# A change to a kernel

A Trainium2 kernel in raw Bass. Each change is traced through the code before it is run; then its result is given, and at the end why.

## The inputs

From the reference program:

~~~python
kernel_name = 'mk_adj_resnorm_d2_adj_r2_2d7a57'
~~~

The reference program's inputs, by name, type and shape:

~~~text
x: float32 [128, 64, 512]
adj: float32 [64, 64]
L0_gnn_bias: float32 [512]
L1_gnn_W_lang: float32 [512, 512]
L1_gnn_W_grav: float32 [512, 512]
L1_gnn_W_V: float32 [512, 512]
L1_gnn_W_O: float32 [512, 512]
L1_gnn_gate_logit: float32 []
L1_gnn_log_sigma: float32 []
~~~

## The kernel

This version passes the check below. Parts that the changes do not touch are left out, as marked.

~~~python
from contextlib import ExitStack
import concourse.bass as bass
from concourse import mybir
F32 = mybir.dt.float32
F16 = mybir.dt.float16
ALU = mybir.AluOpType
ACT = mybir.ActivationFunctionType
X_AXIS = mybir.AxisListType.X
P = 128
EPS_LN = 1e-5
EPS_DEG = 1e-8
EPS_NORM_SQ = 1e-16
TINY = 1e-30
FP16_NORM = 2048.0
class Group:
    def __init__(self, half, parity):
        self.half, self.parity = half, parity
    def next(self):
        return Group(self.half + self.parity, 1 - self.parity)
    def prev(self):
        return Group(self.half - 1 + self.parity, 1 - self.parity)
    def count(self, per_group, n):
        return self.half * (2 * per_group) + (per_group * self.parity + n)
def resnorm_graph_kernel(nc, x, adj, bias, w_lang, w_grav, w_v, w_o, gate, log_sigma, out):
    B, N, D = x.shape
    DC = D // P
    GB = 8
    PAIRS = GB * N // P
    ROWS = GB * N
    G = B // GB
    NBLK = DC * (DC + 1) // 2
    g_last_out = PAIRS * (G - 1)
    assert N == 64 and D == 512 and G % 2 == 0 and ROWS == 512
    def blk(k, c):
        return k * (k + 1) // 2 + c
    x_dram = x.rearrange("(g p q) n d -> g (q n) p d", g=G, p=PAIRS, q=2)
    out_dram = out.rearrange("(g p q) n d -> g (q n) p d", g=G, p=PAIRS, q=2)
    ctx = ExitStack()
    with ctx:
        def sb(name, shape, dt=F32):
            return ctx.enter_context(nc.sbuf_tensor(name, shape, dt))
        def bank(name):
            return ctx.enter_context(nc.psum_tensor(name, [P, 512], F32))
        def sem(name):
            return ctx.enter_context(nc.semaphore(name))
# ... lines 46 to 51 stand in the diff
        p_lo = sb("p_lo", [P, DC, GB, 2, N], F16)
        u = sb("u", [P, PAIRS, D])
        o = sb("o", [P, PAIRS, D])
        t_sb = sb("t_sb", [P, ROWS])
        t_diag = sb("t_diag", [P, ROWS])
        v_diag = sb("v_diag", [P, ROWS])
        s_sb = sb("s_sb", [P, ROWS])
# ... lines 59 to 62 left out
        kt = sb("kt", [P, PAIRS, P])
        stats1 = sb("stats1", [P, PAIRS, 6])
        mv1 = sb("mv1", [P, PAIRS, 2])
        ve1 = sb("ve1", [P, PAIRS])
        rstd1 = sb("rstd1", [P, PAIRS])
        stats2 = sb("stats2", [P, PAIRS, 6])
        mv2 = sb("mv2", [P, PAIRS, 2])
        ve2 = sb("ve2", [P, PAIRS])
        rstd2 = sb("rstd2", [P, PAIRS])
        nmr2 = sb("nmr2", [P, PAIRS])
# ... lines 73 to 76 left out
        deg = sb("deg", [P, GB])
        degr = sb("degr", [P, GB])
        degm = sb("degm", [P, GB])
        dinv = sb("dinv", [P, GB])
        cfac = sb("cfac", [P, GB])
        w_raw = {n: sb(f"w_raw_{n}", [P, DC, D]) for n in ("lang", "grav")}
        w_raw["v"] = u
# ... lines 84 to 90 stand in the diff
        m_hi = sb("m_hi", [P, DC, D], F16)
        m_lo = sb("m_lo", [P, DC, D], F16)
        ident = sb("ident", [P, P])
        ones = sb("ones", [P, P])
        ones_lg = sb("ones_lg", [P, P])
        eye2 = sb("eye2", [P, N])
        eye_g = sb("eye_g", [P, N])
        eye_l = sb("eye_l", [P, N])
        adj2 = sb("adj2", [P, N])
        adj_sq = sb("adj_sq", [P, N])
        wmix = sb("wmix", [P, P])
        not_eye = sb("not_eye", [P, N])
        mask = sb("mask", [P, N])
        bias_b = sb("bias_b", [P, D])
        gate_b = sb("gate_b", [P, 1])
        lsig_b = sb("lsig_b", [P, 1])
        gexp = sb("gexp", [P, 1])
        gexp1 = sb("gexp1", [P, 1])
        wgate = sb("wgate", [P, 1])
# ... lines 110 to 112 left out
        minus_half = sb("minus_half", [P, GB])
        eps_ln = sb("eps_ln", [P, PAIRS])
        ssq = sb("ssq", [P, 3])
        ssq_all = sb("ssq_all", [P, 3])
        rnorm = sb("rnorm", [P, 3])
        up = sb("up", [P, 3])
        down = sb("down", [P, 3])
        t_scale = sb("t_scale", [P, 1])
        wv_scale = sb("wv_scale", [P, 1])
        front = [bank(f"front{i}") for i in range(2)]
        proj = [bank(f"proj{i}") for i in range(3)]
# ... lines 124 to 135 stand in the diff
        wot_copied = sem("wot_copied")
        act_const = sem("act_const")
        sq_summed = sem("sq_summed")
        norm_done = sem("norm_done")
        norm_copied = sem("norm_copied")
        norm_pow = sem("norm_pow")
        scale_ready = sem("scale_ready")
        t_scale_ready = sem("t_scale_ready")
        wt_hi = sem("wt_hi")
        wt_lo = sem("wt_lo")
        l0_done = sem("l0_done")
        y_ready = sem("y_ready")
        stats1_ready = sem("stats1_ready")
        mv1_ready = sem("mv1_ready")
# ... lines 150 to 158 stand in the diff
        u_ready = sem("u_ready")
        gram_done = sem("gram_done")
        t_ready = sem("t_ready")
        tdiag_ready = sem("tdiag_ready")
        diag_ready = sem("diag_ready")
        nsq_ready = sem("nsq_ready")
        rinv_ready = sem("rinv_ready")
# ... lines 166 to 178 left out
        ku_done = sem("ku_done")
        sum_ready = sem("sum_ready")
# ... lines 181 to 190 left out
        def over_columns(small, lo=0, hi=P):
            return small[lo:hi, :].unsqueeze(2).to_broadcast([hi - lo, GB, N])
        def over_batches(square_, lo=0, hi=P):
            return square_[lo:hi, :].unsqueeze(1).to_broadcast([hi - lo, GB, N])
        L, GR = slice(0, N), slice(N, P)
        block = ctx.enter_context(nc.Block())
        @block.sync
        def _(sp):
            def load(g):
                sp.dma_start(x_in[g.parity][:, :, :], x_dram[g.half * 2 + g.parity]).then_inc(x_loaded[g.parity], 16)
            def store(g):
                sp.wait_ge(out_ready, g.count(4, 4))
                sp.dma_start(out_dram[g.half * 2 + g.parity], o[:, :, :]).then_inc(stored, 16)
            def reload(g):
                sp.wait_ge(l0_done, g.count(4, 4))
# ... lines 206 to 214 stand in the diff
                reload(Group(i, 1))
                store(Group(i, 0))
                reload(Group(i + 1, 0))
                store(Group(i, 1))
            last = G // 2 - 2
            reload(Group(last, 1))
            for g in (Group(last, 0), Group(last, 1), Group(last + 1, 0)):
                store(g)
            end = Group(last + 1, 1)
            for n, p in enumerate((0, 2, 1, 3)):
                sp.wait_ge((out_ready, out_ready_dve)[p // 2], (g_last_out, 0)[p // 2] + p % 2 + 1)
                sp.dma_start(out_dram[2 * end.half + end.parity][:, p, :], o[:, p, :]).then_inc(stored, 16)
            sp.wait_ge(stored, 16 * (G - 1 + PAIRS))
        def run(engine, iteration, back):
            iteration(Group(0, 0), has_prev=False, has_next=True)
            with engine.Fori(0, G // 2 - 1) as i:
                iteration(Group(i, 1), has_prev=True, has_next=True)
                iteration(Group(i + 1, 0), has_prev=True, has_next=True)
            iteration(Group(G // 2 - 1, 1), has_prev=True, has_next=False)
            back(Group(G // 2 - 1, 1))
        @block.tensor
        def _(pe):
            def mix(g, p, first=False):
                if p == 0:
                    pe.wait_ge(x_loaded[g.parity], g.half * 16 + 16)
# ... lines 240 to 260 stand in the diff
                else:
                    pe.wait_ge(plo_ready, g.count(8, j - 2))
                passes = [(k, a, b) for k in range(c, DC)
                          for a, b in ((l_hi, ht_hi), (l_hi, ht_lo), (l_lo, ht_hi))]
                for n, (k, a, b) in enumerate(passes):
                    mm = pe.matmul(proj[j % 3][:, :], a[s][:, blk(k, c), :], b[g.parity][:, k, :],
                                   start=(n == 0), stop=(n == len(passes) - 1))
                mm.then_inc(proj_done, 1)
            def values(g, p):
# ... lines 270 to 274 left out
                passes = [(k, a, b) for k in range(DC)
                          for a, b in ((ht_hi, m_hi), (ht_hi, m_lo), (ht_lo, m_hi))]
                for n, (k, a, b) in enumerate(passes):
                    mm = pe.matmul(proj[j % 3][:, :], a[g.parity][:, k, p * P:(p + 1) * P], b[:, k, :],
                                   start=(n == 0), stop=(n == len(passes) - 1))
                mm.then_inc(proj_done, 1)
            def gram(g, first):
                pe.wait_ge(phi_ready, g.count(8, 8))
                pe.wait_ge(plo_ready, g.count(8, 8))
                if not first:
                    pe.wait_ge(s_ready, g.prev().count(1, 1))
                passes = [(c, a, t) for c in range(DC)
                          for a, t in ((p_hi, ht_hi), (p_hi, ht_lo), (p_lo, ht_hi))]
                for b in range(GB):
                    for n, (c, a, t) in enumerate(passes):
                        mm = pe.matmul(ps_t[:, b * N:(b + 1) * N],
                                       a[:, c, b, :, :].rearrange("p s n -> p (s n)"),
                                       t[g.parity][:, c, b * N:(b + 1) * N],
                                       start=(n == 0), stop=(n == len(passes) - 1))
                mm.then_inc(gram_done, 1)
            def symmetrise(g):
                pe.wait_ge(t_ready, g.count(1, 1))
                for b in range(GB):
                    for half, eye in ((L, eye_l), (GR, eye_g)):
                        mm = pe.matmul(ps_t[half, b * N:(b + 1) * N], t_sb[:, b * N:(b + 1) * N],
                                       eye[:, :], start=True, stop=True)
                mm.then_inc(sym_done, 1)
            def spread(g, first):
                pe.wait_ge(v_ready, g.count(1, 1))
                if not first:
                    pe.wait_ge(kt_ready, g.prev().count(2, 2))
                pe.matmul(ps_v[:, :], ones_lg[:, :], v_diag[:, :], start=True, stop=True).then_inc(dj_done, 1)
            def kernel_t(g):
                pe.wait_ge(ks_ready, g.count(1, 1))
                for b in range(GB):
                    p, q = b // 2, b % 2
                    mm = pe.matmul(ps_v[q * N:(q + 1) * N, p * N:(p + 1) * N],
                                   ks_sb[:, b * N:(b + 1) * N], eye2[:, :], start=True, stop=True)
                mm.then_inc(kt_done, 1)
            def attend(g, p, to=None):
# ... lines 315 to 323 stand in the diff
                    attend(g, p, [ps_k, *proj][p])
            def iteration(g, has_prev, has_next):
                first = not has_prev
                before = g.prev() if has_prev else None
                nxt = g.next() if has_next else None
                if has_next:
                    mix(nxt, 0)
                    mix(nxt, 1)
                project(g, 0, first)
                if has_next:
                    mix(nxt, 2)
                    mix(nxt, 3)
# ... lines 336 to 347 stand in the diff
                project(g, 7, first)
# ... lines 349 to 366 stand in the diff
            for p in range(PAIRS):
                mix(Group(0, 0), p, first=True)
            for s_n, s in enumerate(("lang", "grav")):
                pe.wait_ge(w_loaded[s], 16)
                for k in range(DC):
                    n = s_n * DC + k
                    if n >= 3:
                        pe.wait_ge(gw_copied, n - 2)
                    for e in range(DC):
                        mm = pe.matmul(proj[n % 3][:, 0:(k + 1) * P], w_raw[s][:, e, k * P:(k + 1) * P],
                                       w_raw[s][:, e, 0:(k + 1) * P], start=(e == 0), stop=(e == DC - 1))
                    mm.then_inc(gw_done, 1)
            pe.wait_ge(w_loaded["o"], 16)
            for c in range(DC):
                if c >= 2:
                    pe.wait_ge(wot_copied, c - 1)
                else:
                    pe.wait_ge(y_ready, c + 3)
                for e in range(DC):
                    mm = pe.transpose(front[c % 2][:, e * P:(e + 1) * P],
                                      w_raw["o"][:, e, c * P:(c + 1) * P], ident[:, :])
                mm.then_inc(wot_done, 1)
            pe.wait_ge(sq_summed, 2)
# ... lines 390 to 397 stand in the diff
                pe.wait_ge(gw_copied, n - 2)
                for v in range(DC):
                    mm = pe.matmul(proj[n % 3][:, :], w_raw["v"][:, v, k * P:(k + 1) * P],
                                   wo_t[:, v, :], start=(v == 0), stop=(v == DC - 1))
                mm.then_inc(gw_done, 1)
            pe.wait_ge(gw_copied, 3 * DC)
            pe.wait_ge(wt_lo, 2)
# ... lines 405 to 415 stand in the diff
                act.wait_ge(proj_done, g.count(12, j + 1))
                act.activation(p_hi[:, j % 4, :, j // 4, :], by_batch(proj[j % 3]),
                               ACT.Copy).then_inc(phi_ready, 1)
            def u_copy(g, p):
                act.wait_ge(proj_done, g.count(12, 9 + p))
                act.activation(u[:, p, :], proj[(8 + p) % 3][:, :], ACT.Copy).then_inc(u_ready, 1)
            def t_copy(g, first):
                act.wait_ge(gram_done, g.count(1, 1))
                if first:
                    act.wait_ge(t_scale_ready, 2)
                else:
                    act.wait_ge(s_ready, g.prev().count(1, 1))
                act.activation(t_sb[:, :], ps_t[:, :], ACT.Copy, scale=t_scale[:, 0:1]).then_inc(t_ready, 1)
# ... lines 429 to 431 left out
            def kt_copy(g):
                act.wait_ge(kt_done, g.count(1, 1))
                for q in range(2):
                    half = slice(q * N, (q + 1) * N)
                    act.activation(kt[half, :, half], ps_v[half, 0:PAIRS * N].rearrange("p (a n) -> p a n", a=PAIRS),
                                   ACT.Copy).then_inc(kt_ready, 1)
            def normalise(g, pairs):
                act.wait_ge(nmr2_ready, g.count(1, 1))
                for p in pairs:
                    act.activation(o[:, p, :], o[:, p, :], ACT.Identity, scale=rstd2[:, p:p + 1],
                                   bias=nmr2[:, p:p + 1]).then_inc(out_ready, 1)
            def m_high():
                act.wait_ge(scale_ready, 3)
                act.activation(m_hi[:, :, :].rearrange("p a b -> p (a b)"), m_f32, ACT.Copy,
                               scale=up[:, 2:3]).then_inc(wt_hi, 1)
            def back(g):
                kt_copy(g)
                normalise(g, (0, 1))
            def iteration(g, has_prev, has_next):
                first = not has_prev
                before = g.prev() if has_prev else None
                nxt = g.next() if has_next else None
                p_high(g, 0, first)
# ... lines 455 to 490 stand in the diff
                act.wait_ge(gw_copied, DC * (s_n + 1))
                act.activation(square[s_n][:, 0:NBLK * P], l_f32[s][:, :], ACT.Square,
                               accum_out=ssq[:, s_n:s_n + 1]).then_inc(sq_summed, 1)
# ... lines 494 to 501 stand in the diff
                               scale=up[:, s_n:s_n + 1]).then_inc(wt_hi, 1)
            act.wait_ge(gw_copied, 3 * DC)
            act.wait_ge(sq_summed, 2)
            act.activation(square[0][:, 0:DC * D], m_f32, ACT.Square,
                           accum_out=ssq[:, 2:3]).then_inc(sq_summed, 1)
            act.wait_ge(sq_summed, 3)
            run(act, iteration, back)
        @block.vector
        def _(dve):
            def add_bias(g, p):
                dve.wait_ge(l0_done, g.count(4, p + 1))
                dve.tensor_tensor(y[:, p, :], front[p % 2][:, :], bias_b[:, :], ALU.add).then_inc(y_ready, 1)
            def row_stats(g, p):
                dve.wait_ge(y_ready, g.count(4, p + 1))
                dve.bn_stats(stats1[:, p, :], y[:, p, :]).then_inc(stats1_ready, 1)
            def row_moments(g):
                for p in range(PAIRS):
                    dve.bn_aggr(mv1[:, p, :], stats1[:, p, :]).then_inc(mv1_ready, 1)
            def norm_rows(g):
                dve.wait_ge(rstd1_ready, g.count(1, 1))
# ... lines 522 to 533 stand in the diff
                                  p_hi[:, j % 4, :, j // 4, :], ALU.subtract).then_inc(plo_ready, 1)
            def diagonals(g):
                dve.wait_ge(tdiag_ready, g.count(1, 1))
                dve.reduce_sum(diag[:, :], by_batch(t_diag), X_AXIS).then_inc(diag_ready, 1)
                dve.wait_ge(diag_ready, g.count(1, 1))
                dve.tensor_scalar(nsq[L, :], diag[L, :], 2.0, EPS_NORM_SQ, ALU.mult, ALU.max).then_inc(nsq_ready, 1)
                dve.tensor_scalar(vec[GR, :], diag[GR, :], 2.0, None, ALU.mult).then_inc(nsq_ready, 1)
# ... lines 541 to 545 left out
            def sums(g):
                dve.wait_ge(sym_done, g.count(1, 1))
                dve.tensor_tensor(s_sb[:, :], ps_t[:, :], t_sb[:, :], ALU.add).then_inc(s_ready, 1)
            def distances(g):
                dve.wait_ge(dj_done, g.count(1, 1))
                dve.wait_ge(s_ready, g.count(1, 1))
                dve.scalar_tensor_tensor(out=s_sb[GR, :], in0=s_sb[GR, :], scalar=-2.0, in1=ps_v[GR, :],
                                         op0=ALU.mult, op1=ALU.add).then_inc(d2_ready, 1)
                dve.tensor_tensor(by_batch(w_sb, 0, N), by_batch(ps_v, 0, N), over_batches(mask, 0, N),
                                  ALU.mult).then_inc(mr_ready, 1)
                dve.wait_ge(d2_ready, g.count(2, 1))
                dve.tensor_tensor(by_batch(w_sb, N, P), by_batch(s_sb, N, P), over_columns(vec, N, P),
                                  ALU.add).then_inc(d2_ready, 1)
# ... lines 559 to 562 left out
            def gravities(g):
                dve.wait_ge(exp_ready, g.count(1, 1))
                dve.scalar_tensor_tensor(out=by_batch(a_sb, N, P), in0=by_batch(e_sb, N, P), scalar=1.0,
                                         in1=over_batches(mask, N, P), op0=ALU.min,
                                         op1=ALU.mult).then_inc(a_ready, 1)
            def row_factors(g, between=()):
                steps = iter(between)
                def other():
                    step = next(steps, None)
# ... lines 572 to 584 left out
                dve.reciprocal(dinv[:, :], degm[:, :]).then_inc(deg_ready, 1)
                other()
                dve.wait_ge(deg_ready, g.count(5, 4))
                dve.scalar_tensor_tensor(out=cfac[:, :], in0=dinv[:, :], scalar=wv_scale[:, 0:1], in1=rr[:, :],
                                         op0=ALU.mult, op1=ALU.mult).then_inc(deg_ready, 1)
            def scale_rows(g):
                dve.wait_ge(deg_ready, g.count(5, 5))
                dve.tensor_tensor(by_batch(ks_sb), by_batch(a_sb), over_columns(cfac), ALU.mult).then_inc(ks_ready, 1)
            def residual(g, p, first, source=None):
# ... lines 594 to 600 stand in the diff
            def out_moments(g):
                for p in range(PAIRS):
                    dve.bn_aggr(mv2[:, p, :], stats2[:, p, :]).then_inc(mv2_ready, 1)
            def out_shift(g):
                dve.wait_ge(rstd2_ready, g.count(1, 1))
                dve.scalar_tensor_tensor(out=nmr2[:, :], in0=mv2[:, :, 0], scalar=-1.0, in1=rstd2[:, :],
                                         op0=ALU.mult, op1=ALU.mult).then_inc(nmr2_ready, 1)
            def m_scale():
                dve.wait_ge(norm_done, 2)
                dve.tensor_scalar(ssq_all[:, 2:3], ps_k[:, 2:3], TINY, None, ALU.max).then_inc(norm_copied, 1)
                dve.wait_ge(norm_pow, 2)
                dve.tensor_scalar(up[:, 2:3], rnorm[:, 2:3], FP16_NORM, None, ALU.mult).then_inc(scale_ready, 1)
# ... lines 613 to 619 stand in the diff
                dve.scalar_tensor_tensor(out=m_lo[:, :, :].rearrange("p a b -> p (a b)"), in0=m_f32,
                                         scalar=up[:, 2:3], in1=m_hi[:, :, :].rearrange("p a b -> p (a b)"),
                                         op0=ALU.mult, op1=ALU.subtract).then_inc(wt_lo, 1)
            def back(g):
                similarities(g)
                gravities(g)
                row_factors(g)
                scale_rows(g)
                for p in range(PAIRS):
                    residual(g, p, False, [ps_k, *proj][p])
                    if p:
                        out_stats(g, p - 1)
                out_stats(g, PAIRS - 1)
# ... lines 633 to 637 left out
                for p in (2, 3):
                    dve.tensor_scalar(o[:, p, :], o[:, p, :], rstd2[:, p:p + 1], nmr2[:, p:p + 1],
                                      ALU.mult, ALU.add).then_inc(out_ready_dve, 1)
            def iteration(g, has_prev, has_next):
                first = not has_prev
                before = g.prev() if has_prev else None
                nxt = g.next() if has_next else None
                if has_prev:
                    similarities(before)
                    gravities(before)
                if has_next:
                    add_bias(nxt, 0)
                    add_bias(nxt, 1)
                stats01 = [lambda p=p: row_stats(nxt, p) for p in (0, 1)] if has_next else []
                if has_prev:
                    row_factors(before, stats01)
                    p_low(g, 0)
                    scale_rows(before)
                else:
                    for step in stats01:
                        step()
                    p_low(g, 0)
                if has_next:
                    for p in (2, 3):
                        add_bias(nxt, p)
                    for p in (2, 3):
                        row_stats(nxt, p)
                    dve.wait_ge(stats1_ready, nxt.count(4, 4))
# ... lines 666 to 704 stand in the diff
            dve.wait_ge(pool_const, 10)
            dve.tensor_tensor(wmix[L, L], adj_sq[L, :], eye2[L, :], ALU.add)
            dve.tensor_tensor(wmix[GR, GR], adj_sq[GR, :], eye2[GR, :], ALU.add).then_inc(dve_const, 1)
            dve.tensor_scalar(not_eye[:, :], eye2[:, :], -1.0, 1.0, ALU.mult, ALU.add).then_inc(dve_const, 1)
            dve.wait_ge(dve_const, 4)
# ... lines 710 to 725 stand in the diff
                    dve.wait_ge(gw_done, n + 1)
                    if k:
                        dve.tensor_copy(l_f32[s][:, blk(k, 0) * P:blk(k, k) * P], proj[n % 3][:, 0:k * P])
# ... lines 729 to 742 stand in the diff
            dve.tensor_scalar(ssq_all[:, 0:2], ps_k[:, 0:2], TINY, None, ALU.max).then_inc(norm_copied, 1)
            dve.wait_ge(norm_pow, 1)
            dve.tensor_scalar(up[:, 0:2], rnorm[:, 0:2], FP16_NORM, None, ALU.mult).then_inc(scale_ready, 1)
            dve.wait_ge(scale_ready, 1)
            dve.reciprocal(down[:, 0:2], up[:, 0:2]).then_inc(scale_ready, 1)
# ... lines 748 to 755 stand in the diff
                dve.tensor_copy(m_f32[:, k * D:(k + 1) * D], proj[n % 3][:, :]).then_inc(gw_copied, 1)
                if k < 2:
                    s = ("lang", "grav")[k]
                    dve.wait_ge(wt_hi, k + 1)
                    dve.scalar_tensor_tensor(out=l_lo[s][:, :, :].rearrange("p a b -> p (a b)"), in0=l_f32[s][:, :],
                                             scalar=up[:, k:k + 1],
                                             in1=l_hi[s][:, :, :].rearrange("p a b -> p (a b)"),
                                             op0=ALU.mult, op1=ALU.subtract).then_inc(wt_lo, 1)
            run(dve, iteration, back)
        @block.gpsimd
        def _(pool):
            def inverse_std(g, mv_ready, mv, ve_ready, ve, rstd_ready, rstd):
                pool.wait_ge(mv_ready, g.count(4, 4))
                pool.tensor_tensor(ve[:, :], mv[:, :, 1], eps_ln[:, :], ALU.add).then_inc(ve_ready, 1)
                pool.wait_ge(ve_ready, g.count(1, 1))
                pool.tensor_tensor(rstd[:, :], ve[:, :], minus_half[:, 0:PAIRS], ALU.pow).then_inc(rstd_ready, 1)
            def ln1(g):
                inverse_std(g, mv1_ready, mv1, ve1_ready, ve1, rstd1_ready, rstd1)
            def ln2(g):
                inverse_std(g, mv2_ready, mv2, ve2_ready, ve2, rstd2_ready, rstd2)
            def t_diagonal(g):
                pool.wait_ge(t_ready, g.count(1, 1))
                pool.tensor_tensor(by_batch(t_diag), by_batch(t_sb), over_batches(eye2),
                                   ALU.mult).then_inc(tdiag_ready, 1)
            def inverse_norm(g):
                pool.wait_ge(nsq_ready, g.count(2, 1))
                pool.tensor_tensor(vec[L, :], nsq[L, :], minus_half[L, :], ALU.pow).then_inc(rinv_ready, 1)
                pool.tensor_tensor(rr[L, :], nsq[L, :], minus_half[L, :], ALU.pow).then_inc(rr_ready, 1)
            def iteration(g, has_prev, has_next):
                if not has_prev:
                    pool.wait_ge(norm_copied, 2)
                    pool.tensor_tensor(rnorm[:, 2:3], ssq_all[:, 2:3], minus_half[:, 2:3], ALU.pow).then_inc(norm_pow, 1)
                if has_next:
                    ln1(g.next())
                if has_prev:
                    ln2(g.prev())
                t_diagonal(g)
                inverse_norm(g)
            pool.memset(ident[:, :], 0.0).then_inc(pool_const, 1)
            pool.wait_ge(pool_const, 1)
            pool.affine_select(out=ident[:, :], in_=ident[:, :], compare_op=ALU.not_equal, fill=1.0, base=0,
                               pattern=[[-1, P]], channel_multiplier=1).then_inc(pool_const, 1)
            pool.wait_ge(pool_const, 2)
            pool.tensor_copy(eye2[L, :], ident[L, 0:N]).then_inc(pool_const, 1)
            pool.wait_ge(pool_const, 3)
            pool.tensor_copy(eye2[GR, :], ident[GR, N:P]).then_inc(pool_const, 1)
            pool.wait_ge(pool_const, 4)
            pool.memset(ones_lg[:, :], 0.0).then_inc(pool_const, 1)
            pool.wait_ge(pool_const, 5)
            pool.memset(ones_lg[L, 0:N], 1.0).then_inc(pool_const, 1)
            pool.wait_ge(pool_const, 6)
            pool.memset(ones_lg[GR, N:P], 1.0).then_inc(pool_const, 1)
            pool.wait_ge(pool_const, 7)
            pool.memset(kt[:, :, :], 0.0).then_inc(pool_const, 1)
# ... lines 810 to 816 stand in the diff
            run(pool, iteration, ln2)
_INS = ["x", "adj", "L0_gnn_bias", "L1_gnn_W_lang", "L1_gnn_W_grav", "L1_gnn_W_V", "L1_gnn_W_O",
        "L1_gnn_gate_logit", "L1_gnn_log_sigma"]
def kernel(**inputs):
    import numpy as np
    import concourse.bacc as bacc
# ... lines 823 to 834 left out
~~~

## The check

Each version is built for the chip and then run in the instruction-level simulator with its race detector on. The run must end, and the outputs must be finite and agree with the reference within bounds. A version can fail by a data race, a semaphore race, a deadlock, NaN or inf, wrong values, a read of memory that it has not written, or a refusal by the build. The simulator fills memory that was never written with NaN and refuses most reads of bytes that still belong to an earlier tile.

## Change 1, to the kernel above

~~~diff
--- before.py
+++ after.py
@@ -46,6 +46,8 @@
         x_in = [sb(f"x_in{i}", [P, PAIRS, D]) for i in range(2)]
         y = sb("y", [P, PAIRS, D])
         h = [sb(f"h{i}", [P, PAIRS, D]) for i in range(2)]
+        h_hi = sb("h_hi", [P, PAIRS, D], F16)
+        h_lo = sb("h_lo", [P, PAIRS, D], F16)
         ht_hi = [sb(f"ht_hi{i}", [P, DC, ROWS], F16) for i in range(2)]
         ht_lo = [sb(f"ht_lo{i}", [P, DC, ROWS], F16) for i in range(2)]
         p_hi = sb("p_hi", [P, DC, GB, 2, N], F16)
@@ -84,7 +86,7 @@
         w_raw["o"] = o
         wo_t = sb("wo_t", [P, DC, D])
         l_f32 = {"lang": sb("l_lang_f32", [P, NBLK * P]), "grav": sb("l_grav_f32", [P, NBLK * P])}
-        m_f32 = h[1][:, :, :].rearrange("p a b -> p (a b)")
+        m_f32 = sb("m_f32", [P, DC * D])[:, :]
         square = [t[:, :, :, :, :].bitcast(F32).rearrange("p c b s n -> p (c b s n)") for t in (p_hi, p_lo)]
         l_hi = {s: sb(f"l_{s}_hi", [P, NBLK, P], F16) for s in ("lang", "grav")}
         l_lo = {s: sb(f"l_{s}_lo", [P, NBLK, P], F16) for s in ("lang", "grav")}
@@ -124,12 +126,15 @@
         ps_t = bank("ps_t")
         ps_v = bank("ps_v")
         ps_k = bank("ps_k")
+        ku_bank = [ps_k, *front, ps_k]
         w_loaded = {n: sem(f"w_{n}_loaded") for n in ("lang", "grav", "v", "o")}
         adj_loaded = sem("adj_loaded")
+        bias_loaded = sem("bias_loaded")
         small_loaded = sem("small_loaded")
         x_loaded = [sem(f"x{i}_loaded") for i in range(2)]
         pool_const = sem("pool_const")
         dve_const = sem("dve_const")
+        half_ready = sem("half_ready")
         gw_done = sem("gw_done")
         gw_copied = sem("gw_copied")
         wot_done = sem("wot_done")
@@ -150,9 +155,9 @@
         ve1_ready = sem("ve1_ready")
         rstd1_ready = sem("rstd1_ready")
         h_ready = sem("h_ready")
-        tr_done = sem("tr_done")
-        hthi_ready = sem("hthi_ready")
-        htlo_ready = sem("htlo_ready")
+        hhi_ready = sem("hhi_ready")
+        hlo_ready = sem("hlo_ready")
+        ht_loaded = [sem(f"ht{i}_loaded") for i in range(2)]
         proj_done = sem("proj_done")
         phi_ready = sem("phi_ready")
         plo_ready = sem("plo_ready")
@@ -206,9 +211,14 @@
                 load(Group(g.half + 1, g.parity))
             view = {n: w.rearrange("(c p) d -> p c d", p=P)
                     for n, w in (("lang", w_lang), ("grav", w_grav), ("v", w_v), ("o", w_o))}
+            sp.dma_start(adj2[0:N, :], adj).then_inc(adj_loaded, 16)
+            sp.dma_start(adj2[N:P, :], adj).then_inc(adj_loaded, 16)
             load(Group(0, 0))
+            sp.dma_start(bias_b[:, :], bias.unsqueeze(0).to_broadcast([P, D])).then_inc(bias_loaded, 16)
             for n in ("lang", "grav", "o", "v"):
                 sp.dma_start(w_raw[n][:, :, :], view[n]).then_inc(w_loaded[n], 16)
+            sp.dma_start(gate_b[:, :], gate.unsqueeze(0).to_broadcast([P, 1])).then_inc(small_loaded, 16)
+            sp.dma_start(lsig_b[:, :], log_sigma.unsqueeze(0).to_broadcast([P, 1])).then_inc(small_loaded, 16)
             load(Group(0, 1))
             reload(Group(0, 0))
             with sp.Fori(0, G // 2 - 2) as i:
@@ -240,21 +250,13 @@
                 if p >= 2:
                     pe.wait_ge(y_ready, g.count(4, p - 1))
                 elif not first:
-                    pe.wait_ge(htlo_ready, g.prev().count(4, p + 3))
+                    pe.wait_ge(h_ready, g.prev().count(4, 1))
                 pe.matmul(front[p % 2][:, :], wmix[:, :], x_in[g.parity][:, p, :],
                           start=True, stop=True).then_inc(l0_done, 1)
-            def transposes(g, p):
-                pe.wait_ge(h_ready, g.count(4, p + 1))
-                if p >= 2:
-                    pe.wait_ge(htlo_ready, g.count(4, p - 1))
-                for c in range(DC):
-                    mm = pe.transpose(front[p % 2][:, c * P:(c + 1) * P],
-                                      h[g.parity][:, p, c * P:(c + 1) * P], ident[:, :])
-                mm.then_inc(tr_done, 1)
             def project(g, j, first):
                 c, s = j % 4, ("lang", "grav")[j // 4]
                 if j == 0:
-                    pe.wait_ge(htlo_ready, g.count(4, 4))
+                    pe.wait_ge(ht_loaded[g.parity], g.half * 128 + 128)
                 if j < 3:
                     if not first:
                         pe.wait_ge(u_ready, g.prev().count(4, j + 2))
@@ -315,9 +317,9 @@
                 if p == 0:
                     pe.wait_ge(kt_ready, g.count(2, 2))
                     pe.wait_ge(u_ready, g.count(4, 4))
-                elif to is None:
-                    pe.wait_ge(sum_ready, g.count(4, p))
-                pe.matmul((to or ps_k)[:, :], kt[:, p, :], u[:, p, :], start=True, stop=True).then_inc(ku_done, 1)
+                elif p == 3 and to is None:
+                    pe.wait_ge(sum_ready, g.count(4, 1))
+                pe.matmul((to or ku_bank[p])[:, :], kt[:, p, :], u[:, p, :], start=True, stop=True).then_inc(ku_done, 1)
             def back(g):
                 kernel_t(g)
                 for p in range(PAIRS):
@@ -336,12 +338,11 @@
                 project(g, 1, first)
                 if has_prev:
                     kernel_t(before)
-                project(g, 2, first)
-                for p in range(PAIRS):
-                    project(g, 3 + p, first)
-                    if has_prev:
+                    for p in range(PAIRS):
                         attend(before, p)
-                    elif p == 0:
+                for j in range(2, 7):
+                    project(g, j, first)
+                    if first and j == 3:
                         pe.wait_ge(sq_summed, 3)
                         pe.wait_ge(norm_copied, 1)
                         pe.matmul(ps_k[:, 2:3], ones[:, :], ssq[:, 2:3], start=True, stop=True).then_inc(norm_done, 1)
@@ -349,18 +350,10 @@
                 if first:
                     pe.wait_ge(wt_lo, 3)
                 values(g, 0)
-                if has_next:
-                    transposes(nxt, 0)
                 gram(g, first)
-                if has_next:
-                    transposes(nxt, 1)
                 values(g, 1)
-                if has_next:
-                    transposes(nxt, 2)
                 symmetrise(g)
                 values(g, 2)
-                if has_next:
-                    transposes(nxt, 3)
                 spread(g, first)
                 values(g, 3)
             pe.wait_ge(dve_const, 3)
@@ -390,8 +383,6 @@
             pe.wait_ge(dve_const, 1)
             pe.matmul(ps_k[:, 0:2], ones[:, :], ssq[:, 0:2], start=True, stop=True).then_inc(norm_done, 1)
             pe.wait_ge(wot_copied, DC)
-            for p in range(PAIRS):
-                transposes(Group(0, 0), p)
             pe.wait_ge(w_loaded["v"], 16)
             for k in range(DC):
                 n = 2 * DC + k
@@ -405,11 +396,14 @@
             run(pe, iteration, back)
         @block.scalar
         def _(act):
-            def ht_high(g, p):
-                act.wait_ge(tr_done, g.count(4, p + 1))
-                act.activation(ht_hi[g.parity][:, :, p * P:(p + 1) * P],
-                               front[p % 2][:, :].rearrange("p (c n) -> p c n", c=DC),
-                               ACT.Copy).then_inc(hthi_ready, 1)
+            def h_high(g, p):
+                act.wait_ge(h_ready, g.count(4, p + 1))
+                act.activation(h_hi[:, p, :], h[g.parity][:, p, :], ACT.Copy).then_inc(hhi_ready, 1)
+            def transposes(g, pairs):
+                for p in pairs:
+                    for part, part_t in ((h_hi, ht_hi), (h_lo, ht_lo)):
+                        act.dma_start_transpose(part_t[g.parity][:, :, p * P:(p + 1) * P],
+                                                part[:, p, :]).then_inc(ht_loaded[g.parity], 16)
             def p_high(g, j, first):
                 if j == 0 and not first:
                     act.wait_ge(gram_done, g.prev().count(1, 1))
@@ -455,36 +449,42 @@
                 p_high(g, 1, first)
                 if has_prev:
                     kt_copy(before)
-                for j in range(2, 8):
-                    p_high(g, j, first)
-                    if first and j == 4:
-                        m_high()
+                if has_next:
+                    h_high(nxt, 0)
+                p_high(g, 2, first)
+                if has_next:
+                    h_high(nxt, 1)
+                    h_high(nxt, 2)
+                p_high(g, 3, first)
+                if has_next:
+                    h_high(nxt, 3)
+                    act.wait_ge(hlo_ready, nxt.count(4, 2))
+                p_high(g, 4, first)
+                if first:
+                    m_high()
+                if has_next:
+                    transposes(nxt, (0, 1))
+                    act.wait_ge(hlo_ready, nxt.count(4, 4))
+                p_high(g, 5, first)
+                if has_next:
+                    transposes(nxt, (2, 3))
+                if has_prev:
+                    normalise(before, (0,))
+                p_high(g, 6, first)
+                p_high(g, 7, first)
+                if has_prev:
+                    normalise(before, (1, 2))
                 u_copy(g, 0)
-                if has_next:
-                    ht_high(nxt, 0)
-                if has_prev:
-                    normalise(before, (0, 1))
+                if has_prev:
+                    normalise(before, (3,))
                 t_copy(g, first)
-                if has_next:
-                    ht_high(nxt, 1)
-                if has_prev:
-                    normalise(before, (2,))
                 u_copy(g, 1)
-                if has_next:
-                    ht_high(nxt, 2)
-                if has_prev:
-                    normalise(before, (3,))
                 u_copy(g, 2)
-                if has_next:
-                    ht_high(nxt, 3)
                 exponent(g)
                 u_copy(g, 3)
-            act.dma_start(adj2[0:N, :], adj).then_inc(adj_loaded, 16)
-            act.dma_start(adj2[N:P, :], adj).then_inc(adj_loaded, 16)
-            act.dma_start(bias_b[:, :], bias.unsqueeze(0).to_broadcast([P, D])).then_inc(small_loaded, 16)
-            act.dma_start(gate_b[:, :], gate.unsqueeze(0).to_broadcast([P, 1])).then_inc(small_loaded, 16)
-            act.dma_start(lsig_b[:, :], log_sigma.unsqueeze(0).to_broadcast([P, 1])).then_inc(small_loaded, 16)
-            act.wait_ge(small_loaded, 48)
+            for p in range(PAIRS):
+                h_high(Group(0, 0), p)
+            act.wait_ge(small_loaded, 32)
             act.activation(gexp[:, :], gate_b[:, :], ACT.Exp, scale=-1.0).then_inc(act_const, 1)
             act.activation(sexp[:, :], lsig_b[:, :], ACT.Exp, scale=-2.0).then_inc(act_const, 1)
             for s_n, s in enumerate(("lang", "grav")):
@@ -494,8 +494,8 @@
             for c in range(DC):
                 act.wait_ge(wot_done, c + 1)
                 act.activation(wo_t[:, c, :], front[c % 2][:, :], ACT.Copy).then_inc(wot_copied, 1)
-            for p in range(PAIRS):
-                ht_high(Group(0, 0), p)
+            act.wait_ge(hlo_ready, 4)
+            transposes(Group(0, 0), range(PAIRS))
             for s_n, s in enumerate(("lang", "grav")):
                 act.wait_ge(scale_ready, 1)
                 act.activation(l_hi[s][:, :, :].rearrange("p a b -> p (a b)"), l_f32[s][:, :], ACT.Copy,
@@ -522,12 +522,10 @@
                 for p in range(PAIRS):
                     dve.tensor_scalar(h[g.parity][:, p, :], y[:, p, :], mv1[:, p, 0:1], rstd1[:, p:p + 1],
                                       ALU.subtract, ALU.mult).then_inc(h_ready, 1)
-            def ht_low(g, p):
-                cols = slice(p * P, (p + 1) * P)
-                dve.wait_ge(hthi_ready, g.count(4, p + 1))
-                dve.tensor_tensor(ht_lo[g.parity][:, :, cols],
-                                  front[p % 2][:, :].rearrange("p (c n) -> p c n", c=DC),
-                                  ht_hi[g.parity][:, :, cols], ALU.subtract).then_inc(htlo_ready, 1)
+            def h_low(g, p):
+                dve.wait_ge(hhi_ready, g.count(4, p + 1))
+                dve.tensor_tensor(h_lo[:, p, :], h[g.parity][:, p, :], h_hi[:, p, :],
+                                  ALU.subtract).then_inc(hlo_ready, 1)
             def p_low(g, j):
                 dve.wait_ge(phi_ready, g.count(8, j + 1))
                 dve.tensor_tensor(p_lo[:, j % 4, :, j // 4, :], by_batch(proj[j % 3]),
@@ -594,7 +592,7 @@
                 dve.wait_ge(ku_done, g.count(4, p + 1))
                 if p == 0 and not first:
                     dve.wait_ge(stored, g.prev().count(16, 16))
-                dve.tensor_tensor(o[:, p, :], (source or ps_k)[:, :], h[g.parity][:, p, :], ALU.add).then_inc(sum_ready, 1)
+                dve.tensor_tensor(o[:, p, :], (source or ku_bank[p])[:, :], h[g.parity][:, p, :], ALU.add).then_inc(sum_ready, 1)
             def out_stats(g, p):
                 dve.wait_ge(sum_ready, g.count(4, p + 1))
                 dve.bn_stats(stats2[:, p, :], o[:, p, :]).then_inc(stats2_ready, 1)
@@ -613,7 +611,7 @@
                 dve.wait_ge(scale_ready, 3)
                 dve.reciprocal(down[:, 2:3], up[:, 2:3]).then_inc(scale_ready, 1)
                 dve.wait_ge(scale_ready, 4)
-                dve.wait_ge(dve_const, 14)
+                dve.wait_ge(dve_const, 13)
                 dve.tensor_tensor(wv_scale[:, :], wside[:, :], down[:, 2:3], ALU.mult).then_inc(scale_ready, 1)
             def m_low():
                 dve.wait_ge(wt_hi, 3)
@@ -666,39 +664,45 @@
                 p_low(g, 1)
                 if has_next:
                     row_moments(nxt)
+                if has_prev:
+                    residual(before, 0, False)
+                    residual(before, 1, False)
+                    out_stats(before, 0)
+                    residual(before, 2, False)
+                    out_stats(before, 1)
+                    residual(before, 3, False)
+                if has_next:
+                    norm_rows(nxt)
                 p_low(g, 2)
-                for p in range(PAIRS):
-                    p_low(g, 3 + p)
-                    if has_prev:
-                        residual(before, p, False)
-                        out_stats(before, p)
-                    elif p == 0:
-                        m_scale()
-                    elif p == 2:
-                        m_low()
-                if has_prev:
+                if has_next:
+                    h_low(nxt, 0)
+                    h_low(nxt, 1)
+                p_low(g, 3)
+                if has_next:
+                    h_low(nxt, 2)
+                    h_low(nxt, 3)
+                if has_prev:
+                    out_stats(before, 2)
+                    out_stats(before, 3)
                     dve.wait_ge(stats2_ready, before.count(4, 4))
-                p_low(g, 7)
+                p_low(g, 4)
                 if has_prev:
                     out_moments(before)
                 if first:
-                    dve.wait_ge(wt_lo, 3)
-                if has_next:
-                    norm_rows(nxt)
-                    ht_low(nxt, 0)
+                    m_scale()
+                p_low(g, 5)
                 if has_prev:
                     out_shift(before)
-                if has_next:
-                    ht_low(nxt, 1)
+                if first:
+                    m_low()
+                p_low(g, 6)
+                p_low(g, 7)
                 diagonals(g)
-                if has_next:
-                    ht_low(nxt, 2)
                 diagonal_matrices(g)
                 sums(g)
-                if has_next:
-                    ht_low(nxt, 3)
                 distances(g)
             dve.memset(ones[:, :], 1.0).then_inc(dve_const, 1)
+            dve.memset(minus_half[:, :], -0.5).then_inc(half_ready, 1)
             dve.wait_ge(adj_loaded, 32)
             dve.tensor_tensor(adj_sq[:, :], adj2[:, :], adj2[:, :], ALU.mult).then_inc(dve_const, 1)
             dve.wait_ge(dve_const, 2)
@@ -710,16 +714,18 @@
             dve.tensor_tensor(mask[:, :], adj2[:, :], not_eye[:, :], ALU.mult).then_inc(dve_const, 1)
             dve.tensor_copy(eye_l[:, :], ident[:, 0:N]).then_inc(dve_const, 1)
             dve.tensor_copy(eye_g[:, :], ident[:, N:P]).then_inc(dve_const, 1)
-            dve.memset(minus_half[:, :], -0.5).then_inc(dve_const, 1)
             dve.memset(rr[:, :], 1.0).then_inc(dve_const, 1)
             g0 = Group(0, 0)
-            dve.wait_ge(small_loaded, 48)
+            dve.wait_ge(bias_loaded, 16)
             for p in range(PAIRS):
                 add_bias(g0, p)
             for p in range(PAIRS):
                 row_stats(g0, p)
             dve.wait_ge(stats1_ready, 4)
             row_moments(g0)
+            norm_rows(g0)
+            for p in range(PAIRS):
+                h_low(g0, p)
             for s_n, s in enumerate(("lang", "grav")):
                 for k in range(DC):
                     n = s_n * DC + k
@@ -729,14 +735,12 @@
                     done = dve.tensor_scalar(l_f32[s][:, blk(k, k) * P:(blk(k, k) + 1) * P],
                                              proj[n % 3][:, k * P:(k + 1) * P], 0.5, None, ALU.mult)
                     done.then_inc(gw_copied, 1)
-                if s_n == 0:
-                    norm_rows(g0)
             dve.wait_ge(act_const, 2)
             dve.tensor_scalar(gexp1[:, :], gexp[:, :], 1.0, None, ALU.add).then_inc(dve_const, 1)
             dve.tensor_scalar(cexp[:, :], sexp[:, :], -0.5, None, ALU.mult).then_inc(dve_const, 1)
+            dve.wait_ge(dve_const, 10)
+            dve.reciprocal(wgate[:, :], gexp1[:, :]).then_inc(dve_const, 1)
             dve.wait_ge(dve_const, 11)
-            dve.reciprocal(wgate[:, :], gexp1[:, :]).then_inc(dve_const, 1)
-            dve.wait_ge(dve_const, 12)
             dve.tensor_copy(wside[L, :], wgate[L, :]).then_inc(dve_const, 1)
             dve.tensor_scalar(wside[GR, :], wgate[GR, :], -1.0, 1.0, ALU.mult, ALU.add).then_inc(dve_const, 1)
             dve.wait_ge(norm_done, 1)
@@ -748,8 +752,6 @@
             dve.wait_ge(scale_ready, 2)
             dve.tensor_copy(t_scale[L, :], down[L, 0:1]).then_inc(t_scale_ready, 1)
             dve.tensor_copy(t_scale[GR, :], down[GR, 1:2]).then_inc(t_scale_ready, 1)
-            for p in range(PAIRS):
-                ht_low(g0, p)
             for k in range(DC):
                 n = 2 * DC + k
                 dve.wait_ge(gw_done, n + 1)
@@ -810,7 +812,7 @@
             pool.memset(eps_ln[:, :], EPS_LN).then_inc(pool_const, 1)
             pool.memset(wmix[:, :], 0.0).then_inc(pool_const, 1)
             pool.wait_ge(pool_const, 10)
-            pool.wait_ge(dve_const, 8)
+            pool.wait_ge(half_ready, 1)
             ln1(Group(0, 0))
             pool.wait_ge(norm_copied, 1)
             pool.tensor_tensor(rnorm[:, 0:2], ssq_all[:, 0:2], minus_half[:, 0:2], ALU.pow).then_inc(norm_pow, 1)
~~~

### Trace

1. Diff, in order.
- SBUF: h_hi and h_lo (fp16) added, and m_f32 leaves h[1] for its own tensor.
- `ku_bank = [ps_k, *front, ps_k]`; semaphores bias_loaded, half_ready, hhi_ready, hlo_ready and ht_loaded[2] added, while tr_done, hthi_ready and htlo_ready go.
- sync: the adj, bias and small loads move here.
- PE: mix waits on h_ready; PE transposes go; project 0 waits on ht_loaded; attend uses ku_bank, waits on sum_ready only at p == 3, and all four attends move before project 2.
- ACT: h_high and DMA transposes; iteration reordered.
- DVE: h_low; residual reads ku_bank; iteration reordered; dve_const renumbered.
- Pool: waits on half_ready.

2. Space. Growth is 4096 + 4096 + 8192 = 16384 bytes per partition. The large printed tensors come to about 170 KB, and four left-out lines plausibly add 8 KB. That is far from 208 KiB.

3. Startup constants. dve_const counts ones 1, adj_sq 2, wmix 3, not_eye 4, mask/eye_l/eye_g/rr 8, gexp1 and cexp 10, wgate 11, wside 13. The waits 10, 11 and 13 match. minus_half is signalled by half_ready before Pool's ln1(Group(0,0)). small_loaded gets two DMAs, 32, which matches ACT. bias_loaded reaches 16 before add_bias. Each closes.

4. Startup cycle? ACT h_high(g0) waits on h_ready. DVE norm_rows(g0) waits on rstd1_ready from Pool, which needs mv1_ready 4 and half_ready. PE's mix(g0, 2) and mix(g0, 3) need y_ready 1 and 2. DVE then does h_low(g0) before the gw copies, and PE's later gw matmuls wait on those. No cycle.

5. DMA transposes: operands and reuse. Operands are fp16, 128 partitions, issued from the ACT queue with an SBUF destination, which meets the constraints the Trainium skill gives for the X-bar. All transposes are on one queue, so there is one stream. Per group there are 4 × 2 × 16 = 128 increments; project(g, 0) waits for half*128 + 128, the full total, never a partial one. Can h_high(nxt) overwrite h_hi while the DMA for g reads it? ACT has passed p_high(g, 0), whose proj_done follows PE's full ht_loaded wait. h_low(nxt) follows hhi_ready, so it is behind the same wait. ht_hi[nxt.parity], last read by gram and values of `before`, is rewritten after p_high(g, 4), whose proj_done comes after those matmuls. Closed.

6. Middle iteration g, cycle check. DVE residual 3 needs attend 3, which needs sum_ready count(4,1) from residual 0. norm_rows(nxt) needs Pool ln1(nxt), fed by row_moments above it. ACT waits hlo_ready 2 after p_high 3; DVE reaches h_low 0, 1 after p_low 2, which needs only phi 3. hlo_ready 4 follows p_low 3, needing phi 4. For the first iteration, m_scale follows p_low 4, PE's norm matmul follows project 3, and m_high follows p_high 4. m_low follows p_low 5, and project 7 needs exactly plo 6. Nothing circular.

7. h reuse. norm_rows(nxt), which writes h[before.parity], is issued after all four residual(before) reads on the same DVE queue; that is queue order alone. m_f32 no longer shares h[1], so the first iteration is free.

8. front banks, first direction: may mix(nxt, 0) write front[0] while a residual still reads it? The wait is `pe.wait_ge(h_ready, g.prev().count(4, 1))`. That increment is norm_rows of the current group, issued on DVE after the earlier iteration's residuals 1 and 2, and the Trainium skill states the VectorE queue is strict FIFO. This direction is ordered.

9. front banks, second direction: attend(before, 1) and attend(before, 2) write front[0] and front[1]. Their last contents are mix(nxt, 2) and mix(nxt, 3), which DVE reads in add_bias(nxt, 2) and add_bias(nxt, 3). Does PE wait for those reads? Take iteration g=1, before=0, nxt=2.
- mix(2, 2) waits y_ready >= 4*2 + 1 = 9, and mix(2, 3) waits >= 10. These cover add_bias(2, 0) and (2, 1) only.
- project(1, 1) waits u_ready only.
- kernel_t(0) waits ks_ready >= 1, signalled by scale_rows(0).
- attend(0, 0) waits kt_ready >= 2 and u_ready >= 4, both ACT increments.
- attend(0, 1) and attend(0, 2) wait on nothing; `elif p == 3 and to is None` skips them.

10. Is y_ready 11 or 12 implied indirectly? DVE's order is `row_factors(before, stats01)`, `p_low(g, 0)`, `scale_rows(before)`, then `for p in (2, 3): add_bias(nxt, p)`. So ks_ready comes from the instruction just before those reads and does not cover them. ACT's kt_copy(before) waits only kt_done; p_high(g, 0) and p_high(g, 1) wait gram_done of the previous group and proj_done. u_ready of `before` dates from the previous iteration. No chain leads from add_bias(nxt, 2) or (nxt, 3) to attend 1 or 2.

11. In the old code attend wrote only ps_k in an iteration, so this pair did not exist; the next writer of front was transposes(nxt, 0), behind h_ready. Now PE may write front[0] and front[1] while DVE reads them: same bank and quadrants, same bytes. The Trainium skill names a TensorE write against a VectorE access of one bank and quadrant as a collision. A late add_bias would also read kt·u instead of the mix output.

12. Remaining front uses. The last iteration has no nxt, so it has no such pair, and `back` passes explicit banks. The first iteration has no attend. The pair occurs in every iteration that has both neighbours. ps_k at p = 3 is covered by sum_ready count(4,1), and at p = 0 the previous residual 3 precedes the scale_rows that ks_ready signals.

13. Forecast: counts, buffers and cycles close, but the front banks do not. The unordered PE write against the DVE add_bias read is present on every schedule as a missing order, though actual overlap depends on timing. A race detector should report it first; wrong values are the secondary possibility.

Verdict before the run: it fails with a data race (chance of passing: 7 in 100).

### Result

The version deadlocked.

~~~text
DeadlockException: Deadlock detected!
simulate(): machine quiescent with 64 timeline(s) still parked — deadlock:
  core 0 I-1429: parked on SemWait { wait: SyncWait { sync_type: semaphore, id: 131, ant_name: Some("h_ready"), wait_mode: sem_ge_imm, wait_value: Some(5), wait_reg: None }, receive_overhead_ns: 8 }
  core 0 I-1860: parked on SemWait { wait: SyncWait { sync_type: semaphore, id: 130, ant_name: Some("rstd1_ready"), wait_mode: sem_ge_imm, wait_value: Some(2), wait_reg: None }, receive_overhead_ns: 7 }
[cut]
~~~

## Why change 1 failed

Another version passed the same check. Against the failing version:

~~~diff
--- before.py
+++ after.py
@@ -313,7 +313,9 @@
                     mm = pe.matmul(ps_v[q * N:(q + 1) * N, p * N:(p + 1) * N],
                                    ks_sb[:, b * N:(b + 1) * N], eye2[:, :], start=True, stop=True)
                 mm.then_inc(kt_done, 1)
-            def attend(g, p, to=None):
+            def attend(g, p, to=None, mixed=None):
+                if mixed and p in (1, 2):
+                    pe.wait_ge(y_ready, mixed.count(4, p + 2))
                 if p == 0:
                     pe.wait_ge(kt_ready, g.count(2, 2))
                     pe.wait_ge(u_ready, g.count(4, 4))
@@ -339,7 +341,7 @@
                 if has_prev:
                     kernel_t(before)
                     for p in range(PAIRS):
-                        attend(before, p)
+                        attend(before, p, mixed=nxt)
                 for j in range(2, 7):
                     project(g, j, first)
                     if first and j == 3:
@@ -517,9 +519,11 @@
             def row_moments(g):
                 for p in range(PAIRS):
                     dve.bn_aggr(mv1[:, p, :], stats1[:, p, :]).then_inc(mv1_ready, 1)
-            def norm_rows(g):
+            def norm_rows(g, readers=None):
                 dve.wait_ge(rstd1_ready, g.count(1, 1))
                 for p in range(PAIRS):
+                    if readers:
+                        dve.wait_ge(sum_ready, readers.count(4, p + 1))
                     dve.tensor_scalar(h[g.parity][:, p, :], y[:, p, :], mv1[:, p, 0:1], rstd1[:, p:p + 1],
                                       ALU.subtract, ALU.mult).then_inc(h_ready, 1)
             def h_low(g, p):
@@ -672,7 +676,7 @@
                     out_stats(before, 1)
                     residual(before, 3, False)
                 if has_next:
-                    norm_rows(nxt)
+                    norm_rows(nxt, before)
                 p_low(g, 2)
                 if has_next:
                     h_low(nxt, 0)
@@ -784,11 +788,11 @@
                 pool.tensor_tensor(vec[L, :], nsq[L, :], minus_half[L, :], ALU.pow).then_inc(rinv_ready, 1)
                 pool.tensor_tensor(rr[L, :], nsq[L, :], minus_half[L, :], ALU.pow).then_inc(rr_ready, 1)
             def iteration(g, has_prev, has_next):
+                if has_next:
+                    ln1(g.next())
                 if not has_prev:
                     pool.wait_ge(norm_copied, 2)
                     pool.tensor_tensor(rnorm[:, 2:3], ssq_all[:, 2:3], minus_half[:, 2:3], ALU.pow).then_inc(norm_pow, 1)
-                if has_next:
-                    ln1(g.next())
                 if has_prev:
                     ln2(g.prev())
                 t_diagonal(g)
~~~

The first trip, g = Group(0, 0) with nxt = Group(0, 1), contains a cycle between two in-order engines.

DVE reaches `norm_rows(nxt)` before `p_low(g, 2)`. Its `dve.wait_ge(rstd1_ready, g.count(1, 1))` asks for 2, which matches the parked I-1860. Only Pool's `ln1(g.next())` makes that increment. In Pool's iteration it stands behind `pool.wait_ge(norm_copied, 2)`. The second norm_copied increment is in `m_scale()`, which DVE issues only after `p_low(g, 4)`, behind the parked norm_rows.

ACT stops too: `h_high(nxt, 0)` waits for h_ready 4 + 0 + 1 = 5, the value of I-1429, likely this wait.

The earlier kernel ran m_scale after `p_low(g, 3)` and norm_rows(nxt) only after `p_low(g, 7)`, so the same Pool order was harmless.

The repair moves `ln1(g.next())` ahead of the norm_copied wait. Its needs, mv1_ready 8 and then ve1_ready 2, come from `row_moments(nxt)` and Pool itself, so the cycle is cured. The code's wait order and the message decide this case. A chip would hang as well: the Trainium skill, "Debugging Trainium Hangs", lists unsatisfiable semaphore waits as a cause.

The trace in hindsight. Step 6 went wrong. It said norm_rows(nxt) "needs Pool ln1(nxt), fed by row_moments above it" and ended "Nothing circular". It assumed that Pool was free to run ln1. Pool's first iteration, printed and untouched by the change, begins with the norm_copied wait for 2. Step 6 placed m_scale after p_low 4 without asking who waits for its increment. Setting those two orders side by side would have shown the cycle. Step 6 also said "project 7 needs exactly plo 6". The printed wait, `g.count(8, j - 2)`, gives 5 for j = 7 in the first group. That slip does not bear on the deadlock. Step 13 repeated the false result when it said that the cycles close.

Steps 9 to 11 found a missing order that does follow from the code: attend 1 and 2 write front banks that add_bias(nxt, 2) and (nxt, 3) may still read. The passing version closes it with `pe.wait_ge(y_ready, mixed.count(4, p + 2))`. No run shows that race alone (not run), and step 13 wrongly ranked it above a deadlock that is met on every schedule.

Step 7 rested on queue order alone. The passing version adds `dve.wait_ge(sum_ready, readers.count(4, p + 1))` before each overwrite of h; whether the check demands it is not run.

To carry over. When a step moves earlier on one engine, follow each semaphore it awaits to the producing engine and read every wait ahead of that producer, first-trip branches included. Then check that none of them needs an instruction now placed behind the moved step.
